# A change to a kernel

A Trainium2 kernel in raw Bass. Each change is traced through the code before it is run; then its result is given, and at the end why.

## The inputs

The reference program's inputs, by name, type and shape:

~~~text
L0_attn_x: float32 [1, 2048, 256]
L0_attn_Wqkv: float32 [256, 768]
L0_attn_Wlr: float32 [256, 12]
L0_attn_Wm: float32 [256, 4]
L0_attn_bm: float32 [4]
L0_attn_Ws: float32 [256, 4]
L0_attn_bs: float32 [4]
L0_attn_Wo: float32 [256, 256]
L0_attn_w0: float32 [4, 64, 64]
L0_attn_w1: float32 [4, 64, 64]
L0_attn_w2: float32 [4, 64, 64]
L0_attn_o_norm_g: float32 [64]
L0_attn_qk_scale: float32 [256, 2]
L0_attn_qk_offset: float32 [256, 2]
L0_ffn_gate_w: float32 [32, 256]
L0_ffn_gate_bias: float32 [32]
L0_ffn_fc1_w: float32 [128, 256]
L0_ffn_fc2_w: float32 [256, 128]
L0_ffn_w1: float32 [32, 128, 128]
L0_ffn_w2: float32 [32, 128, 128]
L0_ffn_shared_up_w: float32 [512, 256]
L0_ffn_shared_down_w: float32 [256, 512]
~~~

## The kernel

This version passes the check below. Parts that the changes do not touch are left out, as marked.

~~~python
import math
from contextlib import ExitStack
import concourse.bass as bass
from concourse import mybir
ALU = mybir.AluOpType
ACT = mybir.ActivationFunctionType
F32 = mybir.dt.float32
I32 = mybir.dt.int32
U32 = mybir.dt.uint32
AX_X = mybir.AxisListType.X
P = 128
D = 256
KT = D // P
HD = 64
NH = 4
G = 2
AHD = 128
NAH = D // AHD
E = 32
NG = 4
EPG = E // NG
SH = 512
SC = SH // P
EU = 4
ROW = P + EPG
# ... lines 26 to 34 stand in the diff
ATT_SCALE = AHD ** -0.5
ROUTED_SCALE = 2.5
NEG = -1e30
TAKEN = -2e30
NS = [(4.0848, -6.8946, 2.927), (3.9505, -6.3029, 2.6377), (3.7418, -5.5913, 2.3037),
      (2.8769, -3.1427, 1.2046), (2.8366, -3.0525, 1.2012)]
NI = len(NS)
LR, MOM, SCL, GATE, SMALL = 0, 12, 16, 20, 52
class Expect:
    def __init__(self, eng, sem, name, first=1, step=1):
        self.eng, self.sem, self.step, self.due = eng, sem, step, first
    def wait(self, skip=0):
        self.eng.wait_ge(self.sem, self.due)
        self.due += self.step + skip
def tiles_of(n):
    return [0] if n == 0 else [t for t in (2 * n - 1, 2 * n) if t < 16]
def build(nc, x, wall_d, rows_d, wo, fast_d, affine_d, fc1T, fc2T, e1T, e2T, upT, downT, ident_d, fixed_d, out):
    T = x.shape[0]
    NT = T // P
    LAST = NT - 1
    NL = NT // 2 + 1
    NJ = 2 * NT + NG - 1
    UNITS = NJ * HALVES
    SORT_STEP, SCAT_STEP = 1, 2
    xs_d = nc.dram_tensor("sorted_rows", [NJ * P, ROW], F32)
    cw_d = nc.dram_tensor("tile_weights", [NJ, P * EPG], F32)
    y_d = nc.dram_tensor("sorted_out", [NJ * P, P], F32)
    with ExitStack() as ctx:
        def sb(name, shape, dtype=F32):
            return ctx.enter_context(nc.sbuf_tensor(name, shape, dtype))
        def bank(name):
            return ctx.enter_context(nc.psum_tensor(name, [P, 512], F32))
        def sem(name):
            return ctx.enter_context(nc.semaphore(name))
        wall = sb("wall", [P, KT, 3 * D + SMALL])
        wo_s = sb("wo_s", [P, KT, D])
        gf_s = sb("gf_s", [P, KT, P + E])
        fc2_s = sb("fc2_s", [P, D])
        up_s = sb("up_s", [P, KT, SH])
        down_s = sb("down_s", [P, SC, D])
        e1_s = [sb(f"e1_s{b}", [P, EPG, P]) for b in range(RING)]
        e2_s = [sb(f"e2_s{b}", [P, EPG, P]) for b in range(RING)]
        xs = [sb(f"xs{b}", [P, ROW]) for b in range(RING)]
# ... lines 78 to 167 left out
        before = sb("before", [P, P])
# ... lines 169 to 242 left out
        SLOTS = sorted([(s, "shared", q) for q, s in enumerate(SHARED)] + [(FIRST + n, "rows", n) for n in range(UNITS)])
        at_slot = {s: (u, kind, n) for u, (s, kind, n) in enumerate(SLOTS)}
        def h_unit(i, k):
            return at_slot.get(PER * i + k, (None, None, None))
        def y_unit(i, k):
            return at_slot.get(PER * i + k - 2, (None, None, None))
        def turn_tile(i, k):
            n = PER * i + k - FIRST - 2
            j = 0 if n == -2 else (n + 3) // 2 if n >= -1 and n % 2 else NJ
            return j if j < NJ else None
        def shared_before(s):
            return sum(q + 2 <= s for q in SHARED)
# ... lines 255 to 265 left out
        def _(sp):
# ... lines 267 to 282 left out
            def load(j):
                b = j % RING
                if j >= RING:
                    sp.wait_ge(e_y, at_slot[FIRST + HALVES * (j - RING + 1) - 1][0] + 1)
# ... lines 287 to 325 left out
        def _(pool):
# ... lines 327 to 345 left out
                t, j = n // 2, n % 2
                if n == 0:
                    for b in range(2):
                        pool.wait_ge(e_ysto[b], 16 * ((NJ + 1 - b) // 2))
                pool.indirect_dma_start(
                    xsrc[:, t, j, 0:P], None, y_d[:, :],
                    bass.IndirectOffsetOnAxis(ap=dest_i[:, t, j:j + 1], axis=0)).then_inc(e_gat[t // 4], 16)
            def prep_n8(m):
                pool.wait_ge(e_ss8, m + 1)
                power(r8[:, 1, :], r8[:, 0, :], half, 8).then_inc(e_n8, 1)
            def prep_kl(m):
                pool.wait_ge(e_lr, m + 1)
                for g in range(G):
                    pool.wait_ge(e_dw[g], m)
                kk = qkn[:, D:2 * D].rearrange("p (h c) -> p h c", c=HD)
                vv = sl[:, 2 * D:3 * D].rearrange("p (h c) -> p h c", c=HD)
                for dst, src, n in ((kl0, kk, 0), (kl2, kk, 2), (vl1, vv, 1)):
                    ins = pool.tensor_tensor(dst[:, :, :], src, lr[:, :, n:n + 1].to_broadcast([P, NH, HD]), ALU.mult)
                ins.then_inc(e_kl, 1)
            def window(m):
                pool.wait_ge(e_as, m)
                pool.wait_ge(e_av, m)
                pool.wait_ge(e_rawv, m + 1)
                pool.tensor_copy(akT[:, :, 0, :], akT[:, :, 1, :])
                pool.tensor_copy(vw[:, 0, :], vw[:, 1, :]).then_inc(e_win, 1)
                pool.wait_ge(e_win, 2 * m + 1)
                pool.tensor_copy(vw[:, 1, :], raw[:, 2 * D:3 * D]).then_inc(e_win, 1)
            def restore_mask():
                pool.wait_ge(e_sm, 1)
                pool.wait_ge(e_later, 16 * NLATER)
                pool.tensor_copy(mask[:, 0, :], mask_prev[:, :]).then_inc(e_mask, 1)
            def k_u(i, g):
                pool.wait_ge(e_kc[g], i + 1)
                pool.tensor_tensor(kt[g][:, 3, :], ks[g][:, 1, :], ks[g][:, 2, :], ALU.mult).then_inc(e_ku[g], 1)
            def ss_pow(i, g):
                pool.wait_ge(e_sst[g], 3 * i + 1)
                power(r3[g][:, 2, :], r3[g][:, 1, :], half, 3).then_inc(e_pw[g], 1)
            def row_pow(m, g):
                pool.wait_ge(e_rn[g], m + 1)
                power(r3[g][:, 4, :], r3[g][:, 3, :], half, 3).then_inc(e_pw[g], 1)
            def rms_pow(i):
                pool.wait_ge(e_msq, 2 * i + 2)
                power(r4[:, 1, :], r4[:, 0, :], neghalf, 4).then_inc(e_rms, 1)
            def body(i, last):
                if last:
                    rms_pow(i)
                    while moved:
                        moved.pop(0)()
                    return
                m = i + 1
# ... lines 396 to 407 stand in the diff
                    for n, st in ((5, 1), (6, 4), (7, 6), (8, 8)):
                        fill[st] = fill.get(st, []) + [lambda n=n: prep_rstd(n)]
                for st in range(4 * NI):
                    for f in fill.get(st, []):
                        f()
                for g in range(G):
                    row_pow(m, g)
                move(i, "row norm", 3)
            def move(i, behind, count):
                order = ("key side", "momentum norm", "output norm", "key norm", "row norm")
                at = (i, order.index(behind))
# ... lines 419 to 425 stand in the diff
                row_pow(0, g)
            prep_n8(0)
            for n in range(1, 5):
                prep_rstd(n)
            window(0)
            prep_kl(0)
            body(0, False)
            for i in range(1, LAST):
                body(i, False)
            body(LAST, True)
        @block.scalar
        def _(act):
            for g in range(G):
                act.dma_start(Wn[g][:, :, :], fast_d[g]).then_inc(e_ttw, 16)
            for dst, src in ((gf_s[:, :, 0:P], fc1T.rearrange("(k p) n -> p k n", p=P)),
                             (gf_s[:, :, P:P + E], wall_d[:, :, 3 * D + GATE:3 * D + SMALL]),
                             (up_s[:, :, :], upT.rearrange("(k p) n -> p k n", p=P))):
                act.dma_start(dst, src).then_inc(e_ffn_w, 16)
            for dst, src in ((down_s[:, :, :], downT.rearrange("(k p) n -> p k n", p=P)), (fc2_s[:, :], fc2T)):
                act.dma_start(dst, src).then_inc(e_ffn_w, 16)
            def a(out_, in_, func, **kw):
                return nc.scalar.activation(out_, in_, func, **kw)
            def ln_apply(n):
                act.wait_ge(e_shift, n)
                if n >= 2:
                    act.wait_ge(e_pt, n - 1)
                for t in tiles_of(n):
                    ins = a(xn[t % 4][:, :], x_all[:, t, :], ACT.Identity, bias=shift[:, t:t + 1], scale=rstd[:, t:t + 1])
                ins.then_inc(e_xn, 1)
            def ln_xnT(n):
                act.wait_ge(e_pt, n + 1)
                t = tiles_of(n)
                src = (M0 if n == 0 else HB)[:, 0:len(t) * D]
                a(xnT_all[:, t[0]:t[-1] + 1, :, :].rearrange("p n k c -> p (n k c)"), src, ACT.Copy).then_inc(e_xnT, 1)
            def gate_out(n):
                act.wait_ge(e_pre, n + 1)
                v = YB[:, 0:2 * (P + E)].rearrange("p (n c) -> p n c", n=2)
                for j in range(2):
                    a(xsrc[:, 2 * n:2 * n + 2, j, 0:P], v[:, :, 0:P], ACT.Copy)
                a(lg[:, 2 * n:2 * n + 2, :], v[:, :, P:P + E], ACT.Copy).then_inc(e_gl, 1)
            def gate_scores():
                act.wait_ge(e_gl, NT // 2)
                a(sc[:, :, :], lg[:, :, :], ACT.Sigmoid).then_inc(e_scores, 1)
            def prep_qk(m):
                act.wait_ge(e_pqa, m + 1)
                act.wait_ge(e_at, m)
                act.wait_ge(e_slv, m)
                a(sig[:, 0:2 * D], M0[:, :], ACT.Sigmoid)
                a(raw[:, 0:2 * D], M0[:, :], ACT.Copy).then_inc(e_rawqk, 1)
            def prep_v(m):
                act.wait_ge(e_pqb, m + 1)
                act.wait_ge(e_win, 2 * m)
                a(sig[:, 2 * D:3 * D], M1[:, 0:D], ACT.Sigmoid)
                a(raw[:, 2 * D:3 * D], M1[:, 0:D], ACT.Copy).then_inc(e_rawv, 1)
            def prep_small(m):
                act.wait_ge(e_z, m + 1)
                act.wait_ge(e_ttt, m)
                a(sgs[:, :], z[:, MOM:GATE], ACT.Sigmoid).then_inc(e_sgs, 1)
# ... lines 484 to 532 left out
            def h_sq(i, k):
                u, kind, n = h_unit(i, k)
                if u is None:
                    return
                flat = hb[u % RING][:, :, :].rearrange("p s t -> p (s t)")
                act.wait_ge(e_hs, 2 * u + 1)
                a(flat, flat, ACT.Square).then_inc(e_hs, 1)
            def y_side(i, k):
# ... lines 541 to 543 left out
                if kind == "rows" and n % HALVES == HALVES - 1:
                    done = n // HALVES
                    act.wait_ge(e_y, u + 1)
                    if done >= 2:
                        act.wait_ge(e_ysto[done % 2], 16 * (done // 2))
                    a(yo[done % 2][:, :], YB[:, 0:P], ACT.Copy).then_inc(e_yo, 1)
                if j is not None:
                    if j >= 2:
                        act.wait_ge(e_h, at_slot[FIRST + HALVES * (j - 1) - 1][0] + 1)
                    a(xsT[j % 2][:, :], YB[:, P:2 * P], ACT.Copy).then_inc(e_xsT, 1)
            def extra(i, k, half):
                n = ln_turn(i, k, half)
                if n is not None:
                    ln_xnT(n)
                    if n < NL - 1:
                        ln_apply(n + 1)
                n = gate_pair(i, k, half)
                if n is not None:
                    gate_out(n)
            def y_slot(i, k):
                y_side(i, k)
                extra(i, k, 0)
            def h_first(i, k):
                h_relu(i, k)
                extra(i, k, 1)
            def h_slot(i, k):
                h_first(i, k)
                h_sq(i, k)
            def probs(i):
                act.wait_ge(e_nb, i + 1)
                for h in range(NAH):
                    ins = a(pr[:, h].rearrange("p w k -> p (w k)"), sm[:, h].rearrange("p w k -> p (w k)"), ACT.Exp,
                            bias=r2[:, 1, h:h + 1], scale=ATT_SCALE, accum_out=r2[:, 2, h:h + 1])
                ins.then_inc(e_pr, 1)
            def probs_T(i):
                act.wait_ge(e_ap, i + 1)
                a(prT[:, :, :, :].rearrange("p h w k -> p (h w k)"), M1[:, :], ACT.Copy).then_inc(e_prT, 1)
            def comb_T(i):
                act.wait_ge(e_ct, i + 1)
                a(combT[:, :, :].rearrange("p h k -> p (h k)"), M1[:, 0:D], ACT.Copy).then_inc(e_combT, 1)
            def last_yT(n):
                act.wait_ge(e_yt, n + 1)
                a(yT[:, :, :].rearrange("p n c -> p (n c)"), HB[:, 0:2 * P], ACT.Copy).then_inc(e_yT, 1)
# ... lines 587 to 594 stand in the diff
                    last_yT(7)
                    comb_T(i)
                    return
                m = i + 1
                k_side(i, 0)
                k_side(i, 1)
                gate_sig(i)
                if i:
                    h_sq(i - 1, PER - 1)
                y_slot(i, 0)
                h_slot(i, 0)
                def to_exp():
                    act.preload_act_table_set("natural_log_exp_and_others")
                def to_sigmoid():
# ... lines 609 to 616 stand in the diff
                        15: [lambda: lr_ln(m), lambda: probs_T(i)], 16: [lambda: h_sq(i, 5)], 17: [to_sigmoid]}
                if i == SORT_STEP:
                    fill[0].append(gate_scores)
                if i == LAST - 1:
                    for n, st in ((0, 4), (1, 8), (2, 12), (3, 16)):
                        fill[st] = fill.get(st, []) + [lambda n=n: last_yT(n)]
                for st in range(4 * NI):
                    if st % 4 == 0:
                        for g in range(G):
                            xt(i, g, st // 4)
                    if st % 4 == 3:
                        for g in range(G):
                            ns_x(i, g, st // 4)
                    for f in fill.get(st, []):
                        f()
                y_slot(i, 6)
                comb_T(i)
                h_slot(i, 6)
# ... lines 635 to 641 stand in the diff
            act.preload_act_table_set("sigmoid_and_others")
            act.wait_ge(e_init, 2)
            ln_xnT(0)
            prep_qk(0)
            prep_v(0)
            prep_small(0)
            prep_sq8(0)
            for g in range(G):
                w_T(0, g)
            prep_vT(0)
            act.preload_act_table_set("natural_log_exp_and_others")
            lr_exp(0)
            prep_qkT(0)
            lr_ln(0)
            act.preload_act_table_set("sigmoid_and_others")
            ln_apply(1)
            body(0, False)
            for i in range(1, LAST):
                body(i, False)
            body(LAST, True)
        @block.tensor
        def _(pe):
            x_turn = [Expect(pe, e_x[g], f"x_turn{g}") for g in range(G)]
            xt_in = [Expect(pe, e_xt[g], f"xt_in{g}") for g in range(G)]
            am_in = [Expect(pe, e_am[g], f"am_in{g}") for g in range(G)]
            mp_in = [Expect(pe, e_mp[g], f"mp_in{g}") for g in range(G)]
            d_in = [Expect(pe, e_dgr[g], f"d_in{g}") for g in range(G)]
            wn_in = [Expect(pe, e_wn[g], f"wn_in{g}", first=2) for g in range(G)]
            kl_in = Expect(pe, e_kl, "kl_in")
            pe.wait_ge(e_ident, 16)
            pe.wait_ge(e_init, 2)
            def mm(out_, lhsT, rhs, start=True, stop=True):
                return pe.matmul(out_, lhsT, rhs, start=start, stop=stop)
            def ln_turned(n):
                pe.wait_ge(e_xn, n + 1)
                if n:
                    pe.wait_ge(e_xnT, n)
                for l, t in enumerate(tiles_of(n)):
                    for k in range(KT):
                        ins = pe.transpose((M0 if n == 0 else HB)[:, (l * KT + k) * P:(l * KT + k + 1) * P],
                                           xn[t % 4][:, k * P:(k + 1) * P], ident[:, :])
                ins.then_inc(e_pt, 1)
            def gate_rows(n):
# ... lines 685 to 692 left out
            def prefixes():
# ... lines 694 to 698 left out
            def prep_qk(m):
                pe.wait_ge(e_xnT, turned(m))
                pe.wait_ge(e_gh, m)
                mm(M0[:, :], xnT_all[:, m, 0, :], wall[:, 0, 0:2 * D], True, False)
# ... lines 703 to 706 left out
            def prep_v(m):
                pe.wait_ge(e_to, m)
                for k in range(KT):
                    ins = mm(M1[:, 0:D + GATE], xnT_all[:, m, k, :], wall[:, k, 2 * D:3 * D + GATE], k == 0, k == KT - 1)
                ins.then_inc(e_pqb, 1)
            def prep_mom(m):
                pe.wait_ge(e_sgs, m + 1)
                mm(M1[:, 0:NH], ones[:, :], sgs[:, 0:NH]).then_inc(e_mm, 1)
# ... lines 715 to 770 left out
            def turn_w(m, g):
                if isinstance(m, int):
                    if m == 0:
                        pe.wait_ge(e_ttw, 16 * G)
                    else:
                        pe.wait_ge(e_wn[g], m)
                else:
                    wn_in[g].wait()
                for w in range(3):
                    ins = pe.transpose(CA[g][0:HD, w * P:(w + 1) * P], Wn[g][:, w, :], ident[:, :])
                ins.then_inc(e_wt[g], 1)
# ... lines 782 to 812 left out
            def att_turn_p(i, last):
                pe.wait_ge(e_pr, i + 1)
                if last:
                    pe.wait_ge(e_to, i + 1)
                else:
                    pe.wait_ge(e_qkT, i + 2)
                for h in range(NAH):
                    for w in range(2):
                        n = 2 * h + w
                        ins = pe.transpose(M1[:, n * P:(n + 1) * P], pr[:, h, w, :], ident[:, :])
                ins.then_inc(e_ap, 1)
# ... lines 824 to 829 left out
            def turn_comb(i):
                pe.wait_ge(e_comb, i + 1)
                pe.wait_ge(e_prT, i + 1)
                for k in range(KT):
                    ins = pe.transpose(M1[:, k * P:(k + 1) * P], comb[:, k * P:(k + 1) * P], ident[:, :])
                ins.then_inc(e_ct, 1)
# ... lines 836 to 846 left out
            def shared_down(u, q):
                s = SHARED[q] + 2
                pe.wait_ge(e_hs, 2 * u + 2)
                pe.wait_ge(e_sd, q)
                if turns_before(s):
                    pe.wait_ge(e_xsT, turns_before(s))
                    pe.wait_ge(e_yo, max(0, min(NJ, (s - FIRST - 2) // HALVES)))
# ... lines 854 to 859 left out
            def h_slot(i, k):
                u, kind, n = h_unit(i, k)
                if u is not None:
                    if u == 0:
                        pe.wait_ge(e_xnT, NL)
                    else:
                        pe.wait_ge(e_hs, 2 * u - 1)
                    if kind == "shared":
                        ins = shared_up(n)
                    else:
                        j, b = n // HALVES, n // HALVES % RING
                        if n % HALVES == 0:
                            pe.wait_ge(e_xsT, j + 1)
                            pe.wait_ge(e_tile[b], 32 * (j // RING + 1))
                        for e in range(EU):
                            ins = mm(HB[:, e * P:(e + 1) * P], e1_s[b][:, n % HALVES * EU + e, :], xsT[j % 2][:, :])
                    ins.then_inc(e_h, 1)
                extra(i, k, 1)
            def y_slot(i, k):
                u, kind, n = y_unit(i, k)
                if kind == "shared":
                    shared_down(u, n).then_inc(e_y, 1)
                elif kind == "rows":
                    j, b = n // HALVES, n // HALVES % RING
                    pe.wait_ge(e_hw, n + 1)
                    if n % HALVES == 0:
                        pe.wait_ge(e_yo, j)
                        pe.wait_ge(e_xsT, min(j + 2, NJ))
                        pe.wait_ge(e_sd, shared_before(PER * i + k))
                    for e in range(EU):
                        first, final = n % HALVES == 0 and e == 0, n % HALVES == HALVES - 1 and e == EU - 1
                        ins = mm(YB[:, 0:P], hb[u % RING][:, e, :], e2_s[b][:, n % HALVES * EU + e, :], first, final)
                    ins.then_inc(e_y, 1)
                j = turn_tile(i, k)
                if j is not None:
                    turn_rows(j, PER * i + k)
                extra(i, k, 0)
            def extra(i, k, half):
                n = ln_turn(i, k, half)
                if n is not None:
                    ln_turned(n)
                n = gate_pair(i, k, half)
                if n is not None:
                    gate_rows(n)
            def last_turn(n):
                pe.wait_ge(e_hs, 2 * len(SLOTS))
                pe.wait_ge(e_ys, n + 1)
                pe.wait_ge(e_yT, n)
                for l in range(2):
                    ins = pe.transpose(HB[:, l * P:(l + 1) * P], ys[:, l, :], ident[:, :])
                ins.then_inc(e_yt, 1)
            def last_fc2(n):
                pe.wait_ge(e_yT, n + 1)
                pe.wait_ge(e_fin, n)
                pe.wait_ge(e_sd, len(SHARED))
                for l in range(2):
                    ins = mm(YB[:, l * D:(l + 1) * D], yT[:, l, :], fc2_s[:, :])
                ins.then_inc(e_f2, 1)
            def out_wo(i):
                pe.wait_ge(e_combT, i + 1)
                pe.wait_ge(e_comb, i + 1)
                for k in range(KT):
                    ins = mm(M0[:, 0:D], combT[:, k, :], wo_s[:, k, :], k == 0, k == KT - 1)
                ins.then_inc(e_out, 1)
            def body(i, last):
# ... lines 925 to 939 stand in the diff
                k_side(i, 0)
                k_side(i, 1)
                q_side(i)
                att_turn(i)
                y_slot(i, 0)
                grads(i, 0)
                grads(i, 1)
                h_slot(i, 0)
                prep_qk(m)
                sums(i, 0)
                sums(i, 1)
# ... lines 951 to 963 stand in the diff
                    for n, st in ((0, 6), (1, 10), (2, 14), (3, 18)):
                        fill[st] = fill.get(st, []) + [lambda n=n: last_fc2(n)]
                for st in range(4 * NI):
                    for g in range(G):
                        if st % 4 == 0:
                            ns_turn(g, st // 4 == NI - 1)
                            if st == 0 and g == 0:
                                h_slot(i, 1)
                        elif st % 4 == 1:
                            ns_gram(g, st // 4)
                            if st == 1 and g == 0:
                                y_slot(i, 2)
                        elif st % 4 == 2:
                            ns_square(g)
                        else:
                            ns_apply(g, st // 4)
                    for f in fill.get(st, []):
                        f()
                y_slot(i, 6)
                turn_comb(i)
                h_slot(i, 6)
                if i == LAST - 1:
                    last_turn(4)
# ... lines 987 to 997 stand in the diff
                turn_w(0, g)
            pe.wait_ge(e_const, 16 * NCONST)
            prep_qk(0)
            prep_qk_more(0)
            prep_v(0)
            prep_mom(0)
            prep_turn_v(0)
            prep_turn_qk(0)
            pe.wait_ge(e_ffn_w, 16 * NFFN)
            pe.wait_ge(e_later, 16 * NLATER)
            body(0, False)
            for i in range(1, LAST):
                body(i, False)
            body(LAST, True)
        @block.vector
        def _(dve):
            nc.vector.memset(half[:, :], 0.5)
            nc.vector.memset(neghalf[:, :], -0.5).then_inc(e_init, 1)
            nc.vector.memset(ones[:, :], 1.0)
            nc.vector.memset(beat[:, :, :, :], 0.0)
            nc.vector.memset(zero, 0.0)
            nc.vector.memset(akT[:, :, 1, :], 0.0)
            nc.vector.memset(vw[:, 1, :], 0.0)
            for g in range(G):
                nc.vector.memset(Mom[g][:, :, :], 0.0)
                nc.vector.memset(W1BD[g][:, :], 0.0)
                nc.vector.memset(WT[g][:, :, :], 0.0)
            nc.vector.memset(lt[:, :, :], 0.0).then_inc(e_init, 1)
            rt = Expect(dve, e_rt, "route_step")
            def heads(t, n):
                return t.rearrange("p (h c) -> p h c", h=n)
            def ln_stats(n):
                tiles = tiles_of(n)
                for t in tiles:
                    if t == 0:
                        dve.wait_ge(e_x0, 16)
                    elif t < 5:
                        dve.wait_ge(e_x1, 16)
                    else:
                        dve.wait_ge(e_x2, 16)
                    nc.vector.bn_stats(st6[:, t, :], x_all[:, t, :]).then_inc(e_stats, 1)
                for t in tiles:
                    dve.wait_ge(e_stats, tiles[0] + t + 1)
# ... lines 1041 to 1054 left out
            def prep_z(m):
                dve.wait_ge(e_rawv, m + 1)
                nc.vector.tensor_tensor(z[:, :], M1[:, D:D + GATE], bias[:, 0:GATE], ALU.add).then_inc(e_z, 1)
# ... lines 1058 to 1060 left out
            def prep_silu_v(m):
                dve.wait_ge(e_kl, m)
                dve.wait_ge(e_pnv, m)
                nc.vector.tensor_tensor(sl[:, 2 * D:3 * D], raw[:, 2 * D:3 * D], sig[:, 2 * D:3 * D], ALU.mult)\
                    .then_inc(e_slv, 1)
            def prep_ss8(m):
                dve.wait_ge(e_sq8, m + 1)
                nc.vector.tensor_reduce(r8[:, 0, :], heads(sq8[:, :], 8), AX_X, ALU.add).then_inc(e_ss8, 1)
# ... lines 1069 to 1078 left out
            def prep_mean(m):
                dve.wait_ge(e_mm, m + 1)
                for h in range(2):
                    c = slice(h * HD, (h + 1) * HD)
                    ins = nc.vector.tensor_scalar(mmc[c, :], M1[c, h:NH:2], 1.0 / P, None, ALU.mult)
                ins.then_inc(e_mmc, 1)
# ... lines 1085 to 1209 left out
            def q_norm(i):
                nc.vector.tensor_tensor(r4[:, 2, :], z[:, SCL:GATE], sgs[:, SCL - MOM:GATE - MOM], ALU.mult).then_inc(e_tf, 1)
                dve.wait_ge(e_tf, 3 * i + 1)
                dve.wait_ge(e_rms, i + 1)
                nc.vector.tensor_tensor(r4[:, 3, :], r4[:, 2, :], r4[:, 1, :], ALU.mult).then_inc(e_tf, 1)
                dve.wait_ge(e_tf, 3 * i + 2)
                nc.vector.tensor_tensor(heads(tt1[:, :], NH), heads(to[:, :], NH),
                                        r4[:, 3, :].unsqueeze(2).to_broadcast([P, NH, HD]), ALU.mult).then_inc(e_tf, 1)
                dve.wait_ge(e_tf, 3 * i + 3)
                nc.vector.tensor_tensor(heads(ttt[:, :], NH), heads(tt1[:, :], NH),
                                        og_s[:, :].unsqueeze(1).to_broadcast([P, NH, HD]), ALU.mult).then_inc(e_ttt, 1)
# ... lines 1221 to 1242 left out
            def att_out(i):
                nc.vector.wait_ge(e_pr, i + 1)
                nc.vector.reciprocal(r2[:, 3, :], r2[:, 2, :]).then_inc(e_at2, 1)
                dve.wait_ge(e_at2, 2 * i + 1)
                dve.wait_ge(e_av, i + 1)
                nc.vector.tensor_tensor(heads(att[:, :], NAH), heads(M0[:, 0:D], NAH),
                                        r2[:, 3, :].unsqueeze(2).to_broadcast([P, NAH, P]), ALU.mult).then_inc(e_at2, 1)
                dve.wait_ge(e_at2, 2 * i + 2)
                dve.wait_ge(e_ttt, i + 1)
                nc.vector.tensor_tensor(comb[:, :], att[:, :], ttt[:, :], ALU.add).then_inc(e_comb, 1)
# ... lines 1253 to 1378 left out
                        group_end(0), group_end(1), group_end(2), group_end(3), owners, owner_sum, owner_row, group_base,
                        rank, placed, own, high, low, indices,
                        chosen_sum, inverse, weights, picked(0), summed(0), picked(1), summed(1)]
                return [lambda: biased().then_inc(e_rt, 1)] + [after(step) for step in rest]
            def h_weight(i, k):
                u, kind, n = h_unit(i, k)
                if kind != "rows":
                    return
                j, b = n // HALVES, n // HALVES % RING
                dve.wait_ge(e_hs, 2 * u + 2)
                if n % HALVES == 0:
                    dve.wait_ge(e_gate[b], 32 * (j // RING + 1))
                c = n % HALVES * EU
                gate = cwb[b][:, :].rearrange("p (t e) -> p e t", e=EPG)[:, c:c + EU, :]
                nc.vector.tensor_tensor(hb[u % RING][:, :, :], hb[u % RING][:, :, :], gate, ALU.mult).then_inc(e_hw, 1)
            def shared_add(i, k):
                u, kind, q = y_unit(i, k)
                if kind != "shared":
                    return
                dve.wait_ge(e_y, u + 1)
                dve.wait_ge(e_ot, min(i + (k == PER - 1), q + 1))
                nc.vector.tensor_tensor(x_all[:, q, :], YB[:, D:2 * D], x_all[:, q, :], ALU.add).then_inc(e_sd, 1)
            def last_sum(n):
                if n % 2 == 0:
                    dve.wait_ge(e_gat[n // 2], 16 * 8)
                dve.wait_ge(e_yt, n)
                nc.vector.tensor_tensor(ys[:, :, :], xsrc[:, 2 * n:2 * n + 2, 0, 0:P], xsrc[:, 2 * n:2 * n + 2, 1, 0:P], ALU.add)\
                    .then_inc(e_ys, 1)
            def last_out(n):
                dve.wait_ge(e_f2, n + 1)
                dve.wait_ge(e_ot, min(2 * n + 2, NT))
                dve.wait_ge(e_sd, len(SHARED))
                if n >= 2:
                    dve.wait_ge(e_stored[n % 2], 16 * (n // 2))
                nc.vector.tensor_tensor(fin[n % 2][:, :, :], YB[:, :].rearrange("p (n c) -> p n c", n=2), x_all[:, 2 * n:2 * n + 2, :],
                                        ALU.add).then_inc(e_fin, 1)
            def total(i):
                dve.wait_ge(e_out, i + 1)
                dve.wait_ge(e_sd, shared_before(PER * i + PER - 2))
                nc.vector.tensor_tensor(x_all[:, i, :], M0[:, 0:D], x_all[:, i, :], ALU.add).then_inc(e_ot, 1)
            def body(i, last):
                if last:
                    q_gate(i)
# ... lines 1422 to 1432 stand in the diff
                    return
                m = i + 1
                k_side(i)
                if i:
# ... lines 1437 to 1456 stand in the diff
                    for n, st in ((0, 8), (1, 12), (2, 16), (3, 18)):
                        fill[st] = fill.get(st, []) + [lambda n=n: last_out(n)]
                if i == 0:
                    for n, st in ((5, 0), (6, 2), (7, 4), (8, 6)):
                        fill[st] = fill.get(st, []) + [lambda n=n: ln_stats(n)]
                    for n, st in ((5, 2), (6, 4), (7, 6), (8, 8)):
                        fill[st] = [lambda n=n: ln_shift(n)] + fill.get(st, [])
                for st in range(4 * NI):
                    for g in range(G):
                        if st % 4 in (1, 2):
# ... lines 1467 to 1489 stand in the diff
            ns_consts()
            dve.wait_ge(e_ttw, 16 * G)
            for g in range(G):
                row_sums(0, g)
            for g in range(G):
                dve.wait_ge(e_pw[g], 1)
                nc.vector.tensor_copy(nrm[g][:, :], r3[g][:, 4, :]).then_inc(e_up[g], 3)
            w_bd(0)
            dve.wait_ge(e_const, 16 * NCONST)
            prep_z(0)
            prep_silu_qk(0)
            prep_silu_v(0)
            prep_ss8(0)
            lr_a(0)
            prep_mean(0)
            ln_stats(1)
            ln_stats(2)
            prep_qkn(0)
            lr_b(0)
            ln_shift(1)
            ln_shift(2)
            ln_stats(3)
            ln_stats(4)
            lr_c(0)
            ln_shift(3)
            ln_shift(4)
            routing = route()
            dve.wait_ge(e_later, 16 * NLATER)
            nc.vector.tensor_scalar(before[:, :], fixed[:, 2, :], 0.0, None, ALU.is_lt)
            dve.wait_ge(e_jrow, 1)
            nc.vector.tensor_copy(jrow_f[:, :], jrow[:, :])
            nc.vector.tensor_scalar(jrow_p[:, :], jrow[:, 0:NT], float(P), None, ALU.mult).then_inc(e_jrow, 1)
            body(0, False)
            for i in range(1, LAST):
                body(i, False)
            body(LAST, True)
def kernel(**inputs):
    import numpy as np
    import concourse.bacc as bacc
    from concourse.bass_utils import run_bass_kernel_spmd as run
    a = {k.replace("L0_", ""): np.asarray(v) for k, v in inputs.items()}
    q, k = np.arange(P)[:, None], np.arange(P)[None, :]
    block = np.kron(np.eye(2), np.ones((HD, HD)))
# ... lines 1533 to 1553 left out
~~~

## The check

Each version is built for the chip and then run in the instruction-level simulator with its race detector on. The run must end, and the outputs must be finite and agree with the reference within bounds. A version can fail by a data race, a semaphore race, a deadlock, NaN or inf, wrong values, a read of memory that it has not written, or a refusal by the build. The simulator fills memory that was never written with NaN and refuses most reads of bytes that still belong to an earlier tile.

## Change 1, to the kernel above

~~~diff
--- before.py
+++ after.py
@@ -26,9 +26,10 @@
 RING = 3
 HALVES = EPG // EU
 PER = 8
-FIRST = 4 * PER + 3
-SHARED = [PER + 6, PER + 7, 2 * PER, 2 * PER + 1, 2 * PER + 3, 2 * PER + 4, 2 * PER + 5, 2 * PER + 7,
-          3 * PER, 3 * PER + 2, 3 * PER + 3, 3 * PER + 5, 3 * PER + 6, 4 * PER, 13 * PER + 1, 13 * PER + 3]
+FIRST = 4 * PER + 5
+SHARED = [2 * PER + 1, 2 * PER + 2, 2 * PER + 3, 2 * PER + 5, 2 * PER + 6, 2 * PER + 7,
+          3 * PER, 3 * PER + 1, 3 * PER + 3, 3 * PER + 4, 3 * PER + 6, 3 * PER + 7, 4 * PER, 4 * PER + 1,
+          13 * PER + 3, 13 * PER + 5]
 W0, W2, W1 = range(3)
 BASE_LR = 0.01
 LR_INV = BASE_LR + math.log(-math.expm1(-BASE_LR))
@@ -396,12 +397,12 @@
                 first = i == 0
                 k_u(i, 0)
                 k_u(i, 1)
-                move(i, "key side", 3)
+                move(i, "key side", 4)
                 for g in range(G):
                     ss_pow(i, g)
-                move(i, "momentum norm", 4)
-                fill = {3: [lambda: rms_pow(i), lambda: move(i, "output norm", 5)],
-                        9: [lambda: prep_n8(m), lambda: move(i, "key norm", 5)],
+                move(i, "momentum norm", 5)
+                fill = {3: [lambda: rms_pow(i), lambda: move(i, "output norm", 6)],
+                        9: [lambda: prep_n8(m), lambda: move(i, "key norm", 6)],
                         16: [lambda: window(m)], 17: [lambda: prep_kl(m)]}
                 if first:
                     fill[13] = [restore_mask]
@@ -419,7 +420,7 @@
                 for n in range(count):
                     if at >= SCATTER_AT and len(moved) > 2 * NT or at >= GATHER_AT and moved:
                         moved.pop(0)()
-            SCATTER_AT, GATHER_AT = (2, 3), (13, 2)
+            SCATTER_AT, GATHER_AT = (2, 4), (13, 4)
             moved = [lambda n=n: scatter(n) for n in range(2 * NT)] + [lambda n=n: gather(n) for n in range(2 * NT)]
             prep_rstd(0)
             for g in range(G):
@@ -587,8 +588,9 @@
             def body(i, last):
                 if last:
                     gate_sig(i)
+                    last_yT(5)
+                    act.preload_act_table_set("natural_log_exp_and_others")
                     q_out(i)
-                    act.preload_act_table_set("natural_log_exp_and_others")
                     last_yT(6)
                     probs(i)
                     probs_T(i)
@@ -609,8 +611,8 @@
                     act.preload_act_table_set("sigmoid_and_others")
                 y_slot(i, 1)
                 fill = {0: [lambda: h_slot(i, 1)], 1: [lambda: y_slot(i, 2)], 2: [lambda: q_out(i)], 3: [lambda: h_slot(i, 2)],
-                        4: [lambda: prep_qk(m)], 5: [lambda: prep_v(m), lambda: y_slot(i, 3)], 6: [lambda: h_first(i, 3)],
-                        7: [lambda: prep_small(m), lambda: h_sq(i, 3)],
+                        4: [lambda: prep_qk(m)], 5: [lambda: prep_v(m), lambda: h_slot(i, 3)],
+                        7: [lambda: prep_small(m), lambda: y_slot(i, 3)],
                         8: [lambda: prep_sq8(m)], 9: [lambda: prep_vT(m), lambda: y_slot(i, 4), to_exp],
                         10: [lambda: h_first(i, 4)], 11: [lambda: lr_exp(m), lambda: h_sq(i, 4)], 12: [lambda: prep_qkT(m)],
                         13: [lambda: probs(i), lambda: y_slot(i, 5)], 14: [lambda: h_first(i, 5)],
@@ -635,7 +637,6 @@
                 y_slot(i, 7)
                 if i == LAST - 1:
                     last_yT(4)
-                    last_yT(5)
                 for g in range(G):
                     w_T(m, g)
                 h_first(i, 7)
@@ -925,15 +926,17 @@
                 if last:
                     q_side(i)
                     att_turn(i)
+                    last_turn(5)
                     q_out(i)
+                    last_fc2(5)
                     att_scores(i, True)
                     last_turn(6)
+                    att_turn_p(i, True)
                     last_fc2(6)
-                    att_turn_p(i, True)
                     att_pv(i)
                     last_turn(7)
+                    turn_comb(i)
                     last_fc2(7)
-                    turn_comb(i)
                     out_wo(i)
                     return
                 m = i + 1
@@ -951,13 +954,13 @@
                 prep_qk_more(m)
                 y_slot(i, 1)
                 fill = {2: [lambda: q_out(i)], 3: [lambda: h_slot(i, 2)], 4: [lambda: prep_v(m)],
-                        5: [lambda: y_slot(i, 3)], 6: [lambda: h_slot(i, 3)], 8: [lambda: prep_mom(m)],
+                        5: [lambda: h_slot(i, 3)], 7: [lambda: y_slot(i, 3)], 8: [lambda: prep_mom(m)],
                         9: [lambda: prep_turn_v(m), lambda: y_slot(i, 4)], 10: [lambda: h_slot(i, 4)],
                         11: [lambda: att_scores(i, False)], 12: [lambda: prep_turn_qk(m)],
                         13: [lambda: y_slot(i, 5)], 14: [lambda: h_slot(i, 5)],
                         15: [lambda: att_turn_p(i, False)], 16: [lambda: att_pv(i)]}
                 if i == SORT_STEP:
-                    fill[11] = [prefixes] + fill[11]
+                    fill[14] = [prefixes] + fill[14]
                 if i == LAST - 1:
                     for n, st in ((0, 3), (1, 7), (2, 11), (3, 15)):
                         fill[st] = fill.get(st, []) + [lambda n=n: last_turn(n)]
@@ -987,11 +990,8 @@
                     last_fc2(4)
                 out_wo(i)
                 y_slot(i, 7)
+                turn_w(m, 0)
                 h_slot(i, 7)
-                if i == LAST - 1:
-                    last_turn(5)
-                    last_fc2(5)
-                turn_w(m, 0)
                 turn_w(m, 1)
             ln_turned(0)
             for g in range(G):
@@ -1422,11 +1422,12 @@
                     att_scale(i)
                     last_sum(6)
                     q_ms(i)
+                    last_out(5)
                     att_mask(i)
                     att_max(i)
+                    q_norm(i)
                     last_sum(7)
                     last_out(6)
-                    q_norm(i)
                     att_out(i)
                     total(i)
                     last_out(7)
@@ -1437,20 +1438,20 @@
                     h_weight(i - 1, PER - 1)
                 q_gate(i)
                 grad(i)
+                shared_add(i, 0)
                 sum_copy(i, 0)
                 sum_copy(i, 1)
                 h_weight(i, 0)
                 x_first(i)
-                shared_add(i, 0)
                 fill = {0: [lambda: shared_add(i, 1), lambda: att_scale(i)], 2: [lambda: h_weight(i, 1), lambda: shared_add(i, 2)],
                         3: [lambda: q_ms(i)], 5: [lambda: q_norm(i), lambda: prep_silu_qk(m)],
-                        6: [lambda: h_weight(i, 2), lambda: prep_z(m), lambda: shared_add(i, 3)],
-                        7: [lambda: prep_silu_v(m)], 8: [lambda: prep_ss8(m)],
-                        9: [lambda: h_weight(i, 3), lambda: prep_mean(m)],
+                        6: [lambda: h_weight(i, 2), lambda: prep_z(m)],
+                        7: [lambda: prep_silu_v(m), lambda: h_weight(i, 3)], 8: [lambda: prep_ss8(m), lambda: shared_add(i, 3)],
+                        9: [lambda: prep_mean(m)],
                         10: [lambda: lr_a(m), lambda: prep_qkn(m), lambda: shared_add(i, 4)],
                         12: [lambda: att_mask(i)], 13: [lambda: att_max(i)],
                         14: [lambda: lr_b(m), lambda: shared_add(i, 5)], 15: [lambda: h_weight(i, 4)], 16: [lambda: lr_c(m)],
-                        17: [lambda: att_out(i)], 18: [lambda: h_weight(i, 5)]}
+                        18: [lambda: att_out(i)]}
                 if i == LAST - 1:
                     for n, st in ((0, 0), (1, 5), (2, 9), (3, 13)):
                         fill[st] = fill.get(st, []) + [lambda n=n: last_sum(n)]
@@ -1467,23 +1468,24 @@
                             (ns_a, ns_m)[st % 4 - 1](i, g, st // 4)
                         if st == 4 * NI - 1:
                             update(i, g)
-                        if routing and (i, st) >= (SORT_STEP, 1) and (g or i > SORT_STEP):
-                            routing.pop(0)()
                     for f in fill.get(st, []):
                         f()
+                    if st % 4 != 1 and (i, st) > (SORT_STEP, 1):
+                        for n in range(1 if i == SORT_STEP else 3 if st % 4 == 3 else 2):
+                            if routing:
+                                routing.pop(0)()
                 if i == LAST - 1:
                     last_sum(4)
                 shared_add(i, 6)
+                h_weight(i, 5)
                 renorm(m)
                 w_bd(m)
-                if i == LAST - 1:
-                    last_sum(5)
-                    last_out(4)
                 total(i)
                 shared_add(i, 7)
                 h_weight(i, 6)
                 if i == LAST - 1:
-                    last_out(5)
+                    last_out(4)
+                    last_sum(5)
             dve.wait_ge(e_init, 2)
             ln_stats(0)
             ln_first()
~~~

### Trace

**Step 1, the hunks in order.**
- Constants: `FIRST` goes from 35 to 37 and `SHARED` gets new slots. This touches HB, YB, `e_h`, `e_hs`, `e_y`, `e_sd`.
- Pool `body`: the counts of `move` become 4, 5, 6, 6 (row norm stays 3).
- Pool constants: `SCATTER_AT` (2,3) to (2,4), `GATHER_AT` (13,2) to (13,4). These touch `e_gat`, `xsrc`, `y_d`.
- ScalarE last body: `last_yT(5)` comes in and the table preload goes before `q_out`.
- ScalarE fill: slot 3 moves to stages 5 and 7. `last_yT(5)` leaves step 14.
- TensorE last body: `last_turn(5)` and `last_fc2(5)` come in; the last two pairs are reordered.
- TensorE fill: slot 3 moves, and `prefixes` goes from stage 11 to 14.
- TensorE end of step: `turn_w(m, 0)` goes before `h_slot(i, 7)`; the pair-5 work leaves.
- VectorE last body: `last_out(5)` comes in and `q_norm` moves up.
- VectorE fill: `shared_add(i, 0)`, slot 3, `att_out` (17 to 18) and `h_weight(i, 5)` move.
- VectorE routing: pops come after the fills, on another schedule. `last_out(4)` and `last_sum(5)` move.

**Step 2, slots.** NT is 16: `tiles_of` stops at 16, and `NJ = 2 * NT + NG - 1` gives 35, so UNITS = 70. Rows take h slots 37 to 106 and y slots 39 to 108. The shared slots are 17, 18, 19, 21, 22, 23, 24, 25, 27, 28, 30, 31, 32, 33, 107, 109: sixteen, with none inside 37..106. The last y slot is 111 = (13, 7), so step 14 finds no unit left. `turn_tile` yields j=0 at slot 37, j=1 at 38, j=2 at 40. Row y n=1 also comes at slot 40, before the turn in `y_slot`. The geometry is consistent.

**Step 3, slot 3 across engines.** TensorE issues `h_slot(i, 3)` at stage 5 and `y_slot(i, 3)` at 7. ScalarE has `h_slot(i, 3)` at 5 and `y_slot(i, 3)` at 7. VectorE has `h_weight(i, 3)` at 7 and `shared_add(i, 3)` at 8. Does VectorE demand something before it is produced? `h_weight` waits `e_hs >= 2 * u + 2`, met by ScalarE's `h_sq` at stage 5; `shared_add` waits `e_y >= u + 1`, issued by TensorE at stage 7. Both producers come earlier.

**Step 4, `prefixes` at stage 14.** Can TensorE block there on a routing step that VectorE has not popped? In step 1 the new condition `st % 4 != 1 and (i, st) > (SORT_STEP, 1)` pops at 2, 3, 4, 6, 7, 8, 10, 11, 12, 14: ten pops by the end of stage 14, eleven after 15. The old schedule had eleven by the end of stage 11. What `prefixes` waits for stands in lines left out, so this stays open and carries little weight. Its PSUM bank is unseen too; no shared unit is active before slot 17.

**Step 5, scatter.** From (2,4): row norm of step 2 pops 3; step 3 pops 4+5+6+6+3 = 24, total 27; step 4 pops 4 then 1 of its 5, total 32. All scatters are issued before stage 0 of step 4. Slot 37 is (4,5), at TensorE stage 13, so the issue precedes the need.

**Step 6, gather counts.** `move` pops only when `at >= GATHER_AT`. Now (13,4) is the row norm of step 13, popping 3. Step 14 pops 4, 5, 6, 6, 3 = 24. The total is 27, and 32 gathers exist. The former counts gave 5+5+3 in step 13 and 3+4+5+5+3 in step 14, 33 chances, so nothing was left over. Now gathers n = 27..31 remain: t=13 j=1, then both of t=14 and t=15. They are issued only in the last body:
`rms_pow(i)` and then `while moved: moved.pop(0)()`.

**Step 7, earlier consumers.** `last_sum(0)` at stage 0 of step 14 needs n 0..7. Issued before the loop: 3+4+5 = 12. `last_sum(2)` at stage 9 needs n up to 15; with output norm 18 are issued. `last_sum(4)` after the loop needs n up to 23; with key norm exactly 24 are issued. These are met.

**Step 8, the last group.** `last_sum(6)` has `if n % 2 == 0: dve.wait_ge(e_gat[n // 2], 16 * 8)`, so it waits `e_gat[3] >= 128`. Each gather increments `e_gat[t // 4]` by 16, and group 3 is n = 24..31. At the start of step 15 only 24, 25 and 26 are issued, so `e_gat[3]` reaches 48. The other five stand behind `rms_pow(15)`, which has `pool.wait_ge(e_msq, 2 * i + 2)`, i.e. 32. Who brings `e_msq` to 32? `power(r4[:, 1, :], r4[:, 0, :], ...)` needs the mean square of this step, which VectorE's `q_ms(i)` produces. Its body is left out, but its name, its stage 3 shared with `rms_pow`, and its place before `q_norm` (which waits `e_rms`) agree. VectorE's last body reads `att_scale(i)`, `last_sum(6)`, `q_ms(i)`, so `q_ms(15)` sits behind `last_sum(6)`.

The cycle is VectorE at `last_sum(6)` for `e_gat[3]`, the Pool queue at `rms_pow(15)` for `e_msq`, then VectorE again. The Trainium skill's PSUM page says the VectorE queue is strict FIFO, so `q_ms` cannot overtake the blocked add. Nothing else issues gathers.

**Step 9, remaining moves.** Pair 5 is consistent: VectorE `last_sum(5)` at the end of step 14, TensorE `last_turn(5)` then `last_fc2(5)`, ScalarE `last_yT(5)`, VectorE `last_out(5)`. `last_turn(5)` waits `e_yT >= 5`, met in step 14 by `last_yT(4)`. `last_out(5)` stands after the blocked `last_sum(6)` and so is never reached. `last_out(4)` is now after `total(14)`; its `e_ot >= 10` is long met. `att_turn_p(i, True)` ahead of `last_fc2(6)` waits only `e_pr` and `e_to`, no output of pair 6. Moving `turn_w(m, 0)` before `h_slot(i, 7)` brings a wait on `wn` only, issued by VectorE's `renorm` before `total`; the exact line is unseen.

**Step 10, weighing.** The gather shortfall follows from printed numbers: 27 chances for 32 gathers, and five left behind a wait that only a later VectorE instruction should satisfy. It holds on every schedule, and earlier consumers are satisfied, so step 15 is where the run should stop. The open `prefixes` count, if it failed, would be a hang as well. The forecast is a deadlock in the last step; the one unseen link is the increment of `e_msq` inside `q_ms`.

Verdict before the run: it deadlocks (chance of passing: 6 in 100).

### Result

The version deadlocked.

~~~text
DeadlockException: Deadlock detected!
simulate(): machine quiescent with 14 timeline(s) still parked — deadlock:
  Core 0: DVE waits for PL, PL waits for DVE.
  Core 0: DVE is stuck at I-13990 (EventSemaphore, just before kernel.py:1405): y_gathered3 (Sem242) is 48 and must be >= 128. PL I-1559 (DMACopy, kernel.py:351) would add 16, but comes 2 instructions after I-1556, where PL is stuck; 4 more instructions would add to it.
  Core 0: PL is stuck at I-1556 (TensorTensor, kernel.py:331): ms (Sem195) is 30 and must be >= 32. DVE I-13993 (TensorReduce, kernel.py:1207) would add 1, but comes 2 instructions after I-13990, where DVE is stuck; 1 more instruction would add to it.
  Core 0: PE is stuck at I-10292 (EventSemaphore, just before kernel.py:910): y_sum (Sem243) is 6 and must be >= 7. DVE I-13991 (TensorTensor, kernel.py:1405) would add 1, b
~~~

## Trying a fix

Step 8 found it: `y_gathered3` is `e_gat[3]`, at 48 of 128 on VectorE in `last_sum(6)`; `ms` is `e_msq`, at 30 of 32 in Pool's `rms_pow(15)`. The repair can issue the five leftover gathers before that wait; draining `moved` first does so and keeps the changed counts.

~~~diff
--- before.py
+++ after.py
@@ -390,7 +390,7 @@
             def body(i, last):
                 if last:
-                    rms_pow(i)
                     while moved:
                         moved.pop(0)()
+                    rms_pow(i)
                     return
                 m = i + 1
~~~

The five gathers have no wait of their own: only `n == 0` waits for `e_ysto`, and it passed in step 13. They bring `e_gat[3]` from 48 to 128, so `last_sum(6)` and then `q_ms(15)` can run and `rms_pow(15)` gets its count. The printed orders of the last body close no other cycle. The remaining risk is a fault in left-out lines of step 15, such as the output stores or PSUM sharing, which the deadlock may have hidden. Chance of passing: 86 in 100.

The patched version passed the check.

The run confirms that with the five leftover gathers ahead of `rms_pow(15)` step 15 ends and the values pass; it was not run on a chip. The patch cures the fault and keeps every hunk of the change. `rms_pow(15)` now follows the issue of those gathers in Pool's queue. A larger count in `move(i, "row norm", 3)` for step 14, at least 8, would be another place to mend.

## Why change 1 failed

The rule is in the code: each queue issues in order, and the work that would meet each of the two waits is queued behind the other wait. Before the change `GATHER_AT = (13, 2)` gave 13 + 20 = 33 turns for 32 gathers, so the `while moved` loop found nothing left and its place behind `rms_pow(i)` did no harm. On a chip. The unpatched version would hang too: the Trainium skill's PSUM page calls the VectorE queue strict FIFO, and Pool issues the gathers after the blocked instruction. Not run there.

The trace in hindsight. The forecast was right, and by the real cause. Steps 6 and 8 decided it, and both hold.

Step 4 rested on left-out lines for what `prefixes` waits on; the run got past step 1 into step 15, so that doubt did not block. Step 8 took `q_ms` as the source of `e_msq` from names and order; the message names a VectorE TensorReduce two instructions after the blocked wait. Step 9's guess about `turn_w` also did not block, since TensorE reached `last_turn(6)`. The patched version ran to the end of step 15 and passed, so the check found no second fault behind the deadlock.

To carry over. When a change shifts the start or counts of a work list that is drained in portions, add up the turns before each consumer, and check whether the rest of the list, such as a final drain loop, stands behind a wait that only work behind the consumer can satisfy, directly or through other queues.
